# A change to a kernel

A Trainium2 kernel in Tile for eight cores. Each change is traced through the code before it is run; then its result is given, and at the end why.

## The inputs

From the reference program:

~~~python
kernel_name = 'mk_decoder_postln_d1_seqx_r8_4365b9'
~~~

The reference program's inputs, by name, type and shape, before any split over the cores:

~~~text
x: bfloat16 [8, 128, 128]
ctx_1024: bfloat16 [8, 77, 128]
L0_attn_w_qkv: bfloat16 [128, 3072]
L0_attn_w_conv: bfloat16 [16, 1, 13, 1]
L0_attn_w_fc: bfloat16 [1024, 128]
L0_attn_b_fc: bfloat16 [128]
L0_ffn_gate_w: bfloat16 [128, 8]
L0_ffn_w1: bfloat16 [8, 128, 512]
L0_ffn_b1: bfloat16 [8, 512]
L0_ffn_w2: bfloat16 [8, 512, 128]
L0_ffn_b2: bfloat16 [8, 128]
~~~

## The kernel

This version passes the check below.

~~~python
from concourse import mybir
import concourse.bass as bass
from concourse.libnrt import PhysicalAddress
from concourse.replica_groups import get_dma_mask_from_physical, logical_to_physical_core_id
F32 = mybir.dt.float32
F32R = mybir.dt.float32r
BF = mybir.dt.bfloat16
U32 = mybir.dt.uint32
ALU = mybir.AluOpType
ACTF = mybir.ActivationFunctionType
AX = mybir.AxisListType
PSUM = bass.MemoryType.PSUM
ET = mybir.EngineType
def input_shard_spec():
    ax = ("core_a", "core_b", "hbm")
    return {"x": (ax, None, None), "ctx_1024": (ax, None, None)}
def kernel(tc, ins, outs):
    nc = tc.nc
    with tc.tile_pool(name="sb", bufs=1) as sb, tc.tile_pool(name="pv", bufs=1, space=PSUM) as pvp, tc.tile_pool(
        name="ps", bufs=1, space=PSUM
    ) as psp:
        with tc.manual_schedule(engines={ET.PE, ET.DVE, ET.Activation, ET.Pool, ET.SP}):
            body(tc, nc, ins, outs, sb, pvp, psp)
def body(tc, nc, ins, outs, sb, pvp, psp):
    x = ins["x"].rearrange("o t d -> (o t) d")
    ctx = ins["ctx_1024"].rearrange("o t d -> (o t) d")
    wqkv = ins["L0_attn_w_qkv"]
    wconv = ins["L0_attn_w_conv"].rearrange("h a k b -> h (a k b)")
    wfc = ins["L0_attn_w_fc"]
    bfc = ins["L0_attn_b_fc"]
    gate = ins["L0_ffn_gate_w"]
    w1 = ins["L0_ffn_w1"]
    b1 = ins["L0_ffn_b1"]
    w2 = ins["L0_ffn_w2"]
    b2 = ins["L0_ffn_b2"]
    out = outs[0]
    V, S, G, T, Y = nc.vector, nc.scalar, nc.gpsimd, nc.tensor, nc.sync
    def st(shape, dt, name):
        return sb.tile(shape, dt, name=name)
    def ps(shape, name, slot):
        return psp.tile(shape, F32, name=name, tag=slot)
    def q32(k):
        return slice(32 * k, 32 * k + 32)
    def bc4(t):
        return t[:].rearrange("p (o j) -> p o j", o=1).to_broadcast([128, 4, 32])
    def free(later, earlier):
        tc.declare_no_dep(later.ins, earlier.ins, reason="both only read PSUM")
    def row3(ap):
        return ap.rearrange("p (n o) -> p n o", o=1)
    def last_bc(ap, n, k):
        return ap.rearrange("p (n o) -> p n o", o=1).to_broadcast([128, n, k])
    x_sb = st([128, 128], BF, "x_sb")
    Y.dma_start(out=x_sb[:], in_=x[:, :])
    wq = st([128, 1024], BF, "wq")
    S.dma_start(out=wq[:], in_=wqkv[:, 0:1024])
    wc_sb = st([16, 13], BF, "wc_sb")
    Y.dma_start(out=wc_sb[:], in_=wconv[:, :])
    wk = st([128, 1024], BF, "wk")
    Y.dma_start(out=wk[:], in_=wqkv[:, 1024:2048])
    wv = st([128, 1024], BF, "wv")
    Y.dma_start(out=wv[:], in_=wqkv[:, 2048:3072])
    wfc_sb = st([128, 8, 128], BF, "wfc_sb")
    Y.dma_start(out=wfc_sb[:], in_=wfc.rearrange("(c p) o -> p c o", p=128))
    ctx_sb = st([77, 128], BF, "ctx_sb")
    Y.dma_start(out=ctx_sb[:], in_=ctx[:, :])
    bfc_sb = st([128, 1], BF, "bfc_sb")
    Y.dma_start(out=bfc_sb[:], in_=bfc.rearrange("(d o) -> d o", o=1))
    gate_sb = st([128, 8], BF, "gate_sb")
    Y.dma_start(out=gate_sb[:], in_=gate[:, :])
    b1_sb = st([128, 8, 128], BF, "b1_sb")
    b2_sb = st([128, 8, 128], BF, "b2_sb")
    eye3 = st([128, 288], BF, "eye3")
    klBD = st([128, 8, 2, 32], F32, "klBD")
    qlBD = st([128, 8, 128], F32R, "qlBD")
    uBD = st([128, 8, 128], F32R, "uBD")
    wtile = st([128, 512], BF, "wtile")
    V.memset(wtile[:], 0.0)
    def fill(p, *cols):
        for n in cols:
            T.matmul(p[:, 0:n], lhsT=wtile[:, 0:128], rhs=wtile[:, 0:n], start=True, stop=True)
    def warm(name, slot, *cols):
        fill(ps([128, 512], name, slot), *cols)
    G.memset(eye3[:], 0.0)
    G.affine_select(out=eye3[:, 0:128], in_=eye3[:, 0:128], compare_op=ALU.not_equal, fill=1.0, base=0,
                    pattern=[[-1, 128]], channel_multiplier=1)
    G.affine_select(out=eye3[:, 160:288], in_=eye3[:, 160:288], compare_op=ALU.not_equal, fill=1.0, base=-127,
                    pattern=[[1, 128]], channel_multiplier=1)
    V.memset(klBD[:], 0.0)
    V.reduce_max(out=eye3[:, 128:160], in_=eye3[:, 0:128].rearrange("p (m l) -> p m l", l=4), axis=AX.X)
    V.memset(qlBD[:].bitcast(F32), 0.0)
    idf = st([128, 128], F32, "idf")
    V.tensor_copy(idf[:], eye3[:, 0:128])
    iq = st([128, 32], F32, "iq")
    iq35 = st([128, 32], F32, "iq35")
    iq6 = st([128, 32], F32, "iq6")
    iq275 = st([128, 32], F32, "iq275")
    i35, i6875, i275 = bc4(iq35), bc4(iq6), bc4(iq275)
    bones = st([128, 4, 32], F32, "bones")
    qsum = st([128, 4], F32, "qsum")
    aTI = st([128, 4, 64], F32, "aTI")
    onesf = st([1, 128], F32, "onesf")
    def small_consts():
        V.reduce_sum(out=qsum[:], in_=idf[:].rearrange("p (a b) -> p a b", a=4), axis=AX.X)
        V.reduce_sum(out=iq[:], in_=idf[:].rearrange("p (a b) -> p b a", a=4), axis=AX.X)
        V.tensor_scalar(iq35[:], iq[:], -3.5, None, ALU.mult)
        V.tensor_scalar(iq6[:], iq[:], 0.6875, None, ALU.mult)
        V.tensor_scalar(iq275[:], iq[:], 2.75, None, ALU.mult)
        V.tensor_copy(aTI[:, :, 32:64], bc4(iq))
        V.memset(onesf[:], 1.0)
    G.memset(uBD[:].bitcast(F32), 0.0)
    zero = st([128, 1024], BF, "zero")
    G.memset(zero[:].bitcast(F32), 0.0)
    G.memset(b1_sb[:].bitcast(F32), 0.0)
    G.memset(b2_sb[:].bitcast(F32), 0.0)
    mhalf = st([128, 1], F32, "mhalf")
    G.memset(mhalf[:], -0.5)
    euler = st([128, 1], F32, "euler")
    G.memset(euler[:], 2.718281828459045)
    onesb = st([128, 128], BF, "onesb")
    G.memset(onesb[:], 0.0)
    G.memset(onesb[0:1, :], 1.0)
    wpad = st([16, 256], F32, "wpad")
    G.memset(wpad[:], 0.0)
    idr = st([128, 128], F32R, "idr")
    G.tensor_copy(idr[:], eye3[:, 0:128])
    wpad_d = nc.dram_tensor("wpad_d", [16, 256], F32)
    tmat = st([128, 16, 128], F32, "tmat")
    cproj = st([128, 128], BF, "cproj")
    ctxP = st([128, 128], BF, "ctxP")
    ctxTr = st([128, 128], F32R, "ctxTr")
    ctxc = st([128, 128], F32R, "ctxc")
    ind4 = st([128, 4, 128], BF, "ind4")
    EPSC = (128 * 1e-5) ** 0.5
    epsc = st([1, 1], F32, "epsc")
    c1 = st([128, 128], F32R, "c1")
    bfcb = st([128, 128], BF, "bfcb")
    def pool_consts():
        G.tensor_copy(wpad[:, 121:134], wc_sb[:, ::-1])
        G.tensor_scalar(wpad[:, 127:128], wpad[:, 127:128], 1.0, None, ALU.add)
        Y.dma_start(out=wpad_d[:, :], in_=wpad[:])
        Y.dma_start(out=b1_sb[0:4], in_=b1.rearrange("e (c f) -> c e f", c=4))
        Y.dma_start(out=b2_sb[0:1], in_=b2.rearrange("(o e) d -> o e d", o=1))
        G.tensor_copy(bones[:], last_bc(qsum[:], 4, 32))
        G.tensor_scalar(cproj[:], idf[:], -1.0 / 128, None, ALU.add)
        G.memset(ctxP[:], 0.0)
        G.memset(ctxTr[:].bitcast(F32), 0.0)
        G.memset(ctxc[:].bitcast(F32), 0.0)
        G.memset(epsc[:], EPSC)
    def banks(n, name, bank):
        return pvp.tile([128, n, 512], F32, name=name, tag=name, offset=2048 * bank)
    sim2 = banks(1, "sim2", 0)
    warm("warm0", "s3", 512, 512, 512, 512)
    xt_ps = ps([128, 288], "xt_ps", "s0")
    T.matmul(xt_ps[:], lhsT=x_sb[:], rhs=eye3[:], start=True, stop=True)
    warm("warm1", "s3", 512, 512)
    xlhi = st([128, 32], BF, "xlhi")
    V.tensor_copy(xlhi[:], xt_ps[:, 128:160])
    xllo = st([128, 32], BF, "xllo")
    V.tensor_tensor(xllo[:], xt_ps[:, 128:160], xlhi[:], op=ALU.subtract)
    small_consts()
    pool_consts()
    xt = st([128, 128], BF, "xt")
    S.copy(xt[:], xt_ps[:, 0:128])
    xtr = st([128, 128], BF, "xtr")
    S.copy(xtr[:], xt_ps[:, 160:288])
    kl_ps = ps([128, 8, 32], "kl_ps", "s1")
    ql_ps = ps([128, 8, 32], "ql_ps", "s2")
    for p, w in ((ql_ps, wq), (kl_ps, wk)):
        for c in range(8):
            T.matmul(p[:, c, :], lhsT=w[:, c * 128 : (c + 1) * 128], rhs=xlhi[:], start=True, stop=False)
            T.matmul(p[:, c, :], lhsT=w[:, c * 128 : (c + 1) * 128], rhs=xllo[:], start=False, stop=True)
    qlT = st([128, 8, 32], F32, "qlT")
    V.tensor_scalar(qlT[:], ql_ps[:], 1.0 / 32, None, ALU.mult)
    ck0 = S.activation(klBD[0:64, :, 0, :], kl_ps[0:64], ACTF.Copy, scale=0.25)
    ck1 = V.tensor_scalar(klBD[64:128, :, 1, :], kl_ps[64:128], 0.25, None, ALU.mult)
    free(ck1, ck0)
    kT = st([128, 8, 128], F32R, "kT")
    qT = st([128, 8, 128], F32R, "qT")
    v_sb = st([128, 1024], F32R, "v_sb")
    def proj_mm(name, w, rhs, hf, slot):
        p = ps([128, 4, 128], f"{name}{hf}", slot)
        for c in range(4):
            T.matmul(p[:, c, :], lhsT=w[:, (hf * 4 + c) * 128 : (hf * 4 + c + 1) * 128], rhs=rhs, start=True, stop=True)
        return p
    def v_mm(hf, slot):
        p = ps([128, 512], f"v{hf}", slot) if isinstance(slot, str) else slot
        T.matmul(p[:], lhsT=xt[:], rhs=wv[:, hf * 512 : hf * 512 + 512], start=True, stop=True)
        return p
    k0 = proj_mm("kT", wk, xt[:], 0, "s3")
    for c in range(8):
        T.matmul(sim2[q32(c % 4), 0, (c // 4) * 64 : (c // 4) * 64 + 64], lhsT=qlT[:, c, :],
                 rhs=klBD[:, c].rearrange("p e j -> p (e j)"), start=True, stop=True)
    s2 = sim2[:, 0, 0:128].rearrange("p (g j) -> p g j", j=32)
    mx2 = st([128, 4], F32, "mx2")
    V.tensor_reduce(mx2[:], s2, axis=AX.X, op=ALU.max)
    a_A = st([128, 4, 32], F32, "a_A")
    V.tensor_tensor(a_A[:], s2, last_bc(mx2[:], 4, 32), op=ALU.subtract)
    k1 = proj_mm("kT", wk, xt[:], 1, "s0")
    for e in range(2):
        dst = qlBD[64 * e : 64 * e + 64].rearrange("p (g b) (t e i) -> p g (b t) e i", b=2, t=2, e=2)[:, :, 0::3, e, :]
        S.activation(dst, ql_ps[64 * e : 64 * e + 64].rearrange("p (g b) i -> p g b i", b=2), ACTF.Copy, scale=1.0 / 32)
    S.copy(kT[:, 0:4, :], k0[:])
    S.activation(a_A[:], a_A[:], ACTF.Exp)
    S.copy(kT[:, 4:8, :], k1[:])
    al_ps = ps([128, 512], "al_ps", "s1")
    fill(al_ps, 512)
    p3 = ps([128, 4, 128], "sim3", "s2")
    def sim3_mm(lo, hi):
        for g in range(lo, hi):
            for b in range(2):
                T.matmul(p3[:, g, :], lhsT=qlBD[:, 2 * g + b, :], rhs=kT[:, 2 * g + b, :], start=b == 0, stop=b == 1)
    sim3_mm(0, 2)
    qp0 = proj_mm("qT", wq, xtr[:], 0, "s3")
    S.copy(qT[:, 0:4, :], qp0[:])
    kl8 = st([128, 8, 64], F32R, "kl8")
    G.tensor_scalar(kl8[:], klBD[:].rearrange("p c e j -> p c (e j)"), 0.125, None, ALU.mult)
    sm2 = st([128, 4], F32, "sm2")
    V.reduce_sum(out=sm2[:], in_=a_A[:], axis=AX.X)
    V.reciprocal(sm2[:], sm2[:])
    an = st([128, 4, 32], F32, "an")
    V.tensor_tensor(an[:], a_A[:], last_bc(sm2[:], 4, 32), op=ALU.mult)
    sim3_mm(2, 4)
    T.matmul(al_ps[:, 0:128], lhsT=bones[:].rearrange("p r j -> p (r j)"), rhs=an[:].rearrange("p g j -> p (g j)"),
             start=True, stop=True)
    V.transpose(aTI[:, :, 0:32], an[:])
    mine = st([128, 1], F32, "mine")
    V.reduce_max(out=mine[:], in_=al_ps[:, 0:128], axis=AX.X)
    every = st([1, 32], F32, "every")
    with tc.collective(replica_groups=[list(range(8))], shared_outs=[every[:]], sems=1) as cc:
        (recv,) = cc.sems
        inc = cc.remote_dma_broadcast_einops(every[:], mine[0:128:32, :], remote_sem=recv, repeat="R p f -> S f (R p)")
        cc.wait_inc(recv, inc, acquire=[every[:]])
    grid = [(r, g) for r in range(4) for g in range(4)]
    ss = banks(4, "ss", 0)
    for r, g in grid:
        T.matmul(ss[q32(g), r, 64:128], lhsT=aTI[q32(r), g, 0:32], rhs=aTI[q32(r), g, :], start=True, stop=True)
    qp1 = proj_mm("qT", wq, xtr[:], 1, "s0")
    X = st([128, 4, 64], F32, "X0")
    S.copy(X[:], ss[:, :, 64:128])
    S.copy(qT[:, 4:8, :], qp1[:])
    ba_ps = ps([128, 4, 32], "ba_ps", "s3")
    for g, r in grid:
        T.matmul(ba_ps[q32(r), g, :], lhsT=aTI[q32(r), g, 0:32], rhs=aTI[q32(r), g, 0:32], start=True, stop=True)
    r0 = [banks(2, "r0a", 0), banks(2, "r0b", 2)]
    for g, r in grid:
        T.matmul(r0[g // 2][q32(r), g % 2, 0:64], lhsT=X[q32(g), r, 0:32], rhs=X[q32(g), r, :], start=True, stop=True)
    nm3 = st([128, 4], F32, "nm3")
    sm3 = st([128, 4], F32, "sm3")
    a3 = st([128, 4, 128], F32, "a3")
    V.tensor_reduce(nm3[:], p3[:], axis=AX.X, op=ALU.max, negate=True)
    XA = st([128, 4, 64], F32, "XA")
    V.tensor_scalar(XA[:, :, 32:64], an[:], -3.5, None, ALU.mult)
    V.tensor_scalar(XA[:, :, 0:32], ba_ps[:], -3.5, None, ALU.mult)
    c2 = st([128, 128], F32R, "c2")
    iota8 = st([128, 8], F32, "iota8")
    gatef = st([128, 8], F32, "gatef")
    wfs = st([128, 8], F32, "wfs")
    wtr = st([128, 8, 64], F32, "wtr")
    G.memset(ind4[:].bitcast(F32), 0.0)
    G.affine_select(out=ind4[:], in_=ind4[:], compare_op=ALU.not_equal, fill=1.0, base=0,
                    pattern=[[-1, 4], [0, 128]], channel_multiplier=1)
    G.iota(iota8[:], pattern=[[1, 8]], base=0, channel_multiplier=0, allow_small_or_imprecise_dtypes=True)
    G.tensor_copy(gatef[:], gate_sb[:])
    def wtr_half(n):
        G.tensor_tensor(wtr[:, :, 0:n], wtr[:, :, 0:n], wtr[:, :, n : 2 * n], op=ALU.add)
    w1_sb = st([128, 8, 512], BF, "w1_sb")
    w2_sb = st([128, 8, 4, 128], BF, "w2_sb")
    G.tensor_copy(tmat[0:1, :, 0:1], row3(every[:, 0:16]))
    Y.dma_start(out=tmat[:], in_=bass.AP(wpad_d, 0, [[1, 128], [256, 16], [1, 128]]))
    G.tensor_copy(w1_sb[0:1, :, 0:1], row3(every[:, 0:8]))
    G.tensor_copy(w2_sb[0:1, :, 0, 0:1], row3(every[:, 0:8]))
    for hf in range(2):
        e4 = slice(hf * 4, hf * 4 + 4)
        Y.dma_start(out=w1_sb[:, e4, :], in_=w1[e4].rearrange("e d f -> d e f"))
        Y.dma_start(out=w2_sb[:, e4], in_=w2[e4].rearrange("e (c f) o -> f e c o", c=4))
    land = nc.dram_tensor("land", [1024, 128], BF)
    G.tensor_tensor(zero[0:1, 0:1], zero[0:1, 0:1], every[:, 0:1], op=ALU.mult)
    Y.dma_start(out=land[:, :].rearrange("(p a) d -> p (a d)", p=128), in_=zero[:])
    G.tensor_copy(bfcb[:], bfc_sb[:].to_broadcast([128, 128]))
    G.tensor_tensor(wtr[:], wfc_sb[:, :, 0:64], wfc_sb[:, :, 64:128], op=ALU.add)
    for n in (32, 16, 8, 4, 2):
        wtr_half(n)
    G.tensor_tensor(row3(wfs[:]), wtr[:, :, 0:1], wtr[:, :, 1:2], op=ALU.add)
    G.tensor_scalar(wfs[:], wfs[:], 1.0 / 128, None, ALU.mult)
    for g in range(4):
        S.activation(a3[:, g, :], p3[:, g, :], ACTF.Exp, bias=nm3[:, g : g + 1], accum_out=sm3[:, g : g + 1])
    T.matmul(al_ps[:, 128:160], lhsT=onesf[:], rhs=every[:], start=True, stop=True)
    hold = {"a3t": ps([128, 512], "a3t_ps", "s2")}
    p1 = ps([128, 16, 32], "sim1", "s3")
    def sim1_mm(lo, hi):
        for c in range(lo, hi):
            T.matmul(p1[:, 2 * c : 2 * c + 2, :].rearrange("p e j -> p (e j)"), lhsT=qT[:, c, :], rhs=kl8[:, c, :],
                     start=True, stop=True)
    sim1_mm(0, 4)
    vp0 = v_mm(0, "s0")
    sim1_mm(4, 8)
    fill(hold["a3t"], 512)
    sc = st([128, 4], F32, "sc")
    al, na4, a84 = (sc[:, k : k + 1] for k in range(1, 4))
    V.reduce_max(out=sc[:, 0:1], in_=al_ps[:, 128:160], axis=AX.X)
    V.reciprocal(al, sc[:, 0:1])
    Y84 = st([128, 4, 32], F32, "Y84")
    P84 = st([128, 4, 32], F32, "P84")
    S.activation(a84, al, ACTF.Copy, scale=0.84375)
    S.activation(Y84[:], X[:, :, 0:32], ACTF.Copy, scale=a84)
    S.activation(P84[:], X[:, :, 32:64], ACTF.Copy, scale=0.84375)
    S.copy(v_sb[:, 0:512], vp0[:])
    mx1 = st([128, 16], F32, "mx1")
    a1 = st([128, 16, 32], F32, "a1")
    a3r = st([128, 4, 128], F32R, "a3r")
    a3t = st([128, 4, 128], F32R, "a3t")
    sm1 = st([128, 16], F32, "sm1")
    a1n = st([128, 16, 32], F32, "a1n")
    A = st([128, 4, 128], F32R, "A")
    wff = st([128, 8, 128], F32R, "wff")
    f_B = st([128, 4, 128], F32, "f_B")
    def a3t_mm(lo, hi):
        for g in range(lo, hi):
            T.matmul(hold["a3t"][:, g * 128 : g * 128 + 128], lhsT=a3r[:, g, :], rhs=idr[:], start=True, stop=True)
    def u_mm(lo, hi):
        if lo == 0:
            hold["u"] = ps([128, 8, 64], "u_ps", "s1")
        for c in range(lo, hi):
            T.matmul(hold["u"][:, c, :], lhsT=v_sb[:, c * 128 : (c + 1) * 128],
                     rhs=a3t[:, c // 2, (c % 2) * 64 : (c % 2) * 64 + 64], start=True, stop=True)
    def f_mm(lo, hi):
        if lo == 0:
            hold["f"] = ps([128, 4, 128], "pf", "s2")
        for r in range(lo, hi):
            for b in range(2):
                T.matmul(hold["f"][:, r, :], lhsT=uBD[:, r + 4 * b, :], rhs=wff[:, r + 4 * b, :], start=b == 0, stop=b == 1)
    def at_mm(lo, hi):
        for g in range(lo, hi):
            for r in range(4):
                c, e = 4 * (g // 2) + r, g % 2
                T.matmul(hold["at3" if g == 3 else "at"][q32(r), g * 128 : g * 128 + 128], lhsT=a1n[:, 2 * c + e, :], rhs=tmat[:, 2 * c + e, :],
                         start=True, stop=True)
    def consts(k):
        if k == 0:
            cx_ps = hold["cx"] = hold["w"]
            T.matmul(cx_ps[:, 0:77], lhsT=ctx_sb[:], rhs=eye3[0:77, 0:77], start=True, stop=True)
            S.copy(ctxP[:, 0:77], cx_ps[:, 0:77])
            G.tensor_copy(ctxTr[:, 0:77], ctxP[:, 0:77])
        elif k == 1:
            T.matmul(hold["cx"][0:77, 128:256], lhsT=ctxP[:, 0:77], rhs=cproj[:], start=True, stop=True)
        else:
            S.copy(ctxc[0:77, :], hold["cx"][0:77, 128:256])
    def c1_init():
        c1_ps = hold["c1"]
        T.matmul(c1_ps[:, 0:128], lhsT=xt[:], rhs=cproj[:], start=True, stop=False)
        T.matmul(c1_ps[:, 0:128], lhsT=bfcb[:], rhs=cproj[:], start=False, stop=False)
    def u_evac():
        prev = None
        for b in range(2):
            for e in range(2):
                t = 2 * b + e
                cur = (V.tensor_copy if e else S.copy)(uBD[64 * e : 64 * e + 64, 4 * b : 4 * b + 4, 32 * t : 32 * t + 32],
                                                       hold["u"][64 * e : 64 * e + 64, 4 * b : 4 * b + 4, 32 * e : 32 * e + 32])
                if prev is not None:
                    free(cur, prev)
                prev = cur
    def gapA(it):
        if it == 1:
            fill(hold["a3t"], 512, 512)
        elif it == 2:
            c1_init()
            hold["at"] = ps([128, 512], "at_ps", "s3")
            fill(hold["at"], 512, 512)
        elif it == 3:
            u_mm(5, 8)
            fill(hold["at"], 512)
        elif it == 4:
            at_mm(2, 3)
            f_mm(0, 1)
        elif it == 5:
            f_mm(2, 4)
    def gapB(it):
        if it == 0:
            hold["v1"] = v_mm(1, "s0")
            fill(hold["a3t"], 512, 512)
        elif it == 1:
            a3t_mm(0, 4)
            hold["c1"] = ps([128, 129], "c1_ps", "s0")
            T.matmul(hold["c1"][:, 128:129], lhsT=onesf[:], rhs=epsc[:], start=True, stop=True)
        elif it == 2:
            u_mm(0, 5)
            fill(hold["at"], 512)
        elif it == 3:
            at_mm(0, 2)
        elif it == 4:
            f_mm(1, 2)
        elif it == 5:
            hold["at3"] = ps([128, 512], "at3_ps", "s1")
            at_mm(3, 4)
            S.copy(A[:, 3, :], hold["at3"][:, 384:512])
            hold["w"] = ps([128, 512], "warm2", "s2")
    def sideS2(it):
        if it == 0:
            V.tensor_scalar(na4, al, -0.25, None, ALU.mult)
            V.tensor_tensor(hold["Gh0"][:], Y84[:], i35, op=ALU.add)
            V.reciprocal(sm3[:], sm3[:])
            for g in range(4):
                S.activation(a3r[:, g, :], a3[:, g, :], ACTF.Copy, scale=sm3[:, g : g + 1])
            G.tensor_tensor(wff[:], wfc_sb[:], last_bc(wfs[:], 8, 128), op=ALU.subtract)
            V.reduce_max(out=mx1[:, 0:8], in_=p1[:, 0:8, :], axis=AX.X)
        elif it == 1:
            V.tensor_tensor(a1[:], p1[:], last_bc(mx1[:], 16, 32), op=ALU.subtract)
            S.activation(a1[:], a1[:], ACTF.Exp)
        elif it == 2:
            V.reduce_sum(out=sm1[:], in_=a1[:], axis=AX.X)
        elif it == 3:
            u_evac()
        elif it == 4:
            S.preload_act_table(ACTF.Gelu_apprx_tanh)
        elif it == 5:
            S.activation(f_B[:], hold["f"][:], ACTF.Copy, scale=al)
            S.copy(A[:, 0:3, :], hold["at"][:, 0:384].rearrange("p (g t) -> p g t", g=3))
    def sideS1(it):
        if it == 1:
            S.copy(v_sb[:, 512:1024], hold["v1"][:])
            V.reduce_max(out=mx1[:, 8:16], in_=p1[:, 8:16, :], axis=AX.X)
        elif it == 2:
            S.copy(a3t[:], hold["a3t"][:].rearrange("p (g t) -> p g t", g=4))
        elif it == 3:
            V.reciprocal(sm1[:], sm1[:])
            G.tensor_tensor(a1n[:], a1[:], last_bc(sm1[:], 16, 32), op=ALU.mult)
    Gm = None
    for it in range(6):
        last = it == 5
        D = st([128, 4, 32], F32, f"D{it % 2}")
        Tn = st([128, 4, 64], F32, f"Tn{it % 2}")
        Xn = st([128, 4, 64], F32, f"X{(it + 1) % 2}")
        Gn = st([128, 4, 32], F32, f"G{(it + 1) % 2}")
        Gh = st([128, 4, 32], F32, f"Gh{it % 2}")
        lo = 32 if last else 0
        if it == 0:
            hold["Gh0"] = Gh
            for k in range(2):
                V.scalar_tensor_tensor(Tn[:, 2 * k : 2 * k + 2], r0[k][:, :, 0:64], al, XA[:, 2 * k : 2 * k + 2],
                                       op0=ALU.mult, op1=ALU.add)
            for k in range(2):
                V.scalar_tensor_tensor(D[:, 2 * k : 2 * k + 2], Tn[:, 2 * k : 2 * k + 2, 0:32], al, i275[:, 0:2],
                                       op0=ALU.mult, op1=ALU.add)
        else:
            s1 = [banks(2, f"s1a{it}", 0), banks(2, f"s1b{it}", 2)]
            for g, r in grid:
                T.matmul(s1[g // 2][q32(r), g % 2, 0:64], lhsT=Gm[q32(g), r, :], rhs=X[q32(g), r, :], start=True, stop=True)
            if not last:
                V.scalar_tensor_tensor(Gh[:], X[:, :, 0:32], 0.84375, i35, op0=ALU.mult, op1=ALU.add)
            sideS1(it)
            gapA(it)
            for k in range(2):
                V.scalar_tensor_tensor(D[:, 2 * k : 2 * k + 2], s1[k][:, :, 0:32], 0.25, i6875[:, 0:2], op0=ALU.mult,
                                       op1=ALU.add)
            S.copy(Tn[:, 0:2, lo:64], s1[0][:, :, lo:64])
            V.tensor_copy(Tn[:, 2:4, lo:64], s1[1][:, :, lo:64])
        s2 = banks(4, f"s2_{it}", 0)
        for g in range(4):
            for r in range(4):
                T.matmul(s2[q32(g), r, 128 + lo : 192], lhsT=D[q32(r), g, :], rhs=Tn[q32(r), g, lo:64], start=True, stop=True)
        sideS2(it)
        gapB(it)
        if it == 0:
            V.scalar_tensor_tensor(Gn[:], s2[:, :, 128:160], na4, Gh[:], op0=ALU.mult, op1=ALU.add)
            V.scalar_tensor_tensor(Xn[:, :, 0:32], s2[:, :, 128:160], na4, Y84[:], op0=ALU.mult, op1=ALU.add)
            V.scalar_tensor_tensor(Xn[:, :, 32:64], s2[:, :, 160:192], -0.25, P84[:], op0=ALU.mult, op1=ALU.add)
        else:
            if not last:
                V.tensor_tensor(Gn[:], Gh[:], s2[:, :, 128:160], op=ALU.subtract)
            V.scalar_tensor_tensor(Xn[:, :, lo:64], X[:, :, lo:64], 0.84375, s2[:, :, 128 + lo : 192], op0=ALU.mult,
                                   op1=ALU.subtract)
        X, Gm = Xn, Gn
    XP = X
    zf_ps = [banks(2, "zfa", 0), banks(2, "zfb", 2)]
    for g, r in grid:
        T.matmul(zf_ps[g // 2][q32(r), g % 2, 0:128], lhsT=XP[q32(g), r, 32:64], rhs=f_B[q32(g), r, :], start=True, stop=True)
    ZF = st([128, 4, 128], F32R, "ZF")
    for k in range(2):
        V.tensor_copy(ZF[:, k, :], zf_ps[0][:, k, 0:128])
        S.copy(ZF[:, 2 + k, :], zf_ps[1][:, k, 0:128])
    fill(hold["w"], 512)
    consts(0)
    c1_ps = hold["c1"]
    for g in (0, 2, 1, 3):
        T.matmul(c1_ps[:, 0:128], lhsT=A[:, g, :], rhs=ZF[:, g, :], start=False, stop=g == 3)
    ybk = [banks(1, f"y{hf}", hf)[:, 0, :] for hf in range(2)]
    yps = {e: ybk[e % 2][:, e // 2 * 128 : e // 2 * 128 + 128] for e in range(4)}
    hps = {}
    def y_bank(hf):
        T.matmul(ybk[hf][:, 0:256].rearrange("p (e d) -> p e d", e=2), lhsT=onesb[:], rhs=b2_sb[:, hf:4:2, :], start=True,
                 stop=True)
    def h_bank(e, ap):
        hps[e] = ap
    def b1_pre(e):
        T.matmul(hps[e].rearrange("p (c t) -> p c t", c=4), lhsT=b1_sb[:, e, :], rhs=ind4[:], start=True, stop=False)
    h_bank(0, banks(1, "hp0", 2)[:, 0, :])
    h_bank(1, banks(1, "hp1", 3)[:, 0, :])
    junk = st([128, 129], F32, "junk")
    ms = st([128, 1], F32, "ms")
    S.activation(junk[:], c1_ps[:], ACTF.Square, scale=128 ** -0.5, accum_out=ms[:])
    consts(1)
    consts(2)
    V.tensor_copy(c1[:], c1_ps[:, 0:128])
    rs1 = st([128, 1], F32, "rs1")
    G.tensor_tensor(rs1[:], ms[:], mhalf[:], op=ALU.pow)
    fill(ybk[0], 512)
    y_bank(0)
    fill(ybk[1], 512)
    fill(hps[0], 512)
    b1_pre(0)
    dg1 = st([128, 128], F32R, "dg1")
    V.tensor_scalar(dg1[:], idf[:], rs1[:], None, ALU.mult)
    r2_ps = ps([128, 129], "r2_ps", "s2")
    r2t_ps = ps([128, 128], "r2t_ps", "s0")
    T.matmul(r2t_ps[:], lhsT=c1[:], rhs=dg1[:], start=True, stop=True)
    x1T = st([128, 128], F32R, "x1T")
    V.tensor_copy(x1T[:], r2t_ps[:])
    T.matmul(r2_ps[:, 128:129], lhsT=onesf[:], rhs=epsc[:], start=True, stop=True)
    T.matmul(r2_ps[:, 0:128], lhsT=dg1[:], rhs=c1[:], start=True, stop=False)
    hT_ps = ps([128, 128], "hT_ps", "s3")
    T.matmul(hT_ps[:], lhsT=ctxTr[:], rhs=x1T[:], start=True, stop=True)
    ga = st([128, 128], F32R, "ga")
    S.activation(ga[:], hT_ps[:], ACTF.Gelu_apprx_tanh)
    fill(hps[1], 512)
    T.matmul(r2_ps[:, 0:128], lhsT=ga[:], rhs=ctxc[:], start=False, stop=True)
    T.matmul(r2t_ps[:], lhsT=ctxc[:], rhs=ga[:], start=False, stop=True, skip_group_check=True)
    for e, ap in ((2, lambda: ps([128, 512], "hp2", "s1")[:]), (4, lambda: ps([128, 512], "hp4", "s3")[:])):
        h_bank(e, ap())
    for e in (1, 2, 4):
        b1_pre(e)
    def ln_stats(src, tag):
        bst = st([128, 6], F32, "bst" + tag)
        V.bn_stats(out=bst[:], in_=src)
        bag = st([128, 2], F32, "bag" + tag)
        V.bn_aggr(out=bag[:], in_=bst[:])
        rs = st([128, 1], F32, "rs" + tag)
        V.tensor_scalar(bag[:, 1:2], bag[:, 1:2], 1e-5, None, ALU.add)
        G.tensor_tensor(rs[:], bag[:, 1:2], mhalf[:], op=ALU.pow)
        return bag, rs
    ms2 = st([128, 1], F32, "ms2")
    S.activation(junk[:], r2_ps[:], ACTF.Square, scale=128 ** -0.5, accum_out=ms2[:])
    S.preload_act_table(ACTF.Gelu)
    V.tensor_copy(c2[:], r2_ps[:, 0:128])
    rs2 = st([128, 1], F32, "rs2")
    G.tensor_tensor(rs2[:], ms2[:], mhalf[:], op=ALU.pow)
    c2T = st([128, 128], F32, "c2T")
    V.tensor_copy(c2T[:], r2t_ps[:])
    dg2 = st([128, 128], F32R, "dg2")
    V.tensor_scalar(dg2[:], idf[:], rs2[:], None, ALU.mult)
    lg_ps = ps([128, 8], "lg_ps", "s0")
    T.matmul(lg_ps[:], lhsT=c2T[:], rhs=gatef[:], start=True, stop=True)
    lg = st([128, 8], F32, "lg")
    V.tensor_copy(lg[:], lg_ps[:])
    mx8 = st([128, 8], F32, "mx8")
    V.max(out=mx8[:], in_=lg[:])
    h_bank(5, ps([128, 512], "hp5", "s2")[:])
    b1_pre(5)
    x2t_ps = ybk[1][:, 256:384]
    T.matmul(x2t_ps, lhsT=c2[:], rhs=dg2[:], start=True, stop=True)
    x2T = st([128, 128], BF, "x2T")
    V.tensor_copy(x2T[:], x2t_ps)
    h_bank(3, ps([128, 512], "hp3", "s0")[:])
    b1_pre(3)
    ix8 = st([128, 8], U32, "ix8")
    ld = st([128, 8], F32, "ld")
    V.tensor_scalar(ld[:], lg[:], mx8[:, 0:1], rs2[:], ALU.subtract, ALU.mult)
    V.max_index(out=ix8[:], in_max=mx8[:], in_values=lg[:])
    x2 = st([128, 128], F32, "x2")
    V.tensor_scalar(x2[:], c2[:].bitcast(F32), rs2[:], None, ALU.mult)
    ixf = st([128, 1], F32, "ixf")
    V.tensor_copy(ixf[:], ix8[:, 0:1])
    ee = st([128, 8], F32, "ee")
    es = st([128, 1], F32, "es")
    ew = st([128, 1], F32, "ew")
    gt = st([128, 8], F32, "gt")
    S.activation(ee[:], ld[:], ACTF.Tanh, scale=-0.5)
    V.tensor_scalar(ee[:], ee[:], 1.0, None, ALU.add)
    V.reciprocal(ee[:], ee[:])
    V.reduce_sum(out=es[:], in_=ee[:], axis=AX.X)
    V.tensor_scalar(es[:], es[:], 2.0, -8.0, ALU.mult, ALU.add)
    V.reciprocal(ew[:], es[:])
    V.tensor_scalar(gt[:], iota8[:], ixf[:], ew[:], ALU.is_equal, ALU.mult)
    he = {}
    def w1_mm(e):
        for c in range(4):
            T.matmul(hps[e][:, c * 128 : c * 128 + 128], lhsT=w1_sb[:, e, c * 128 : (c + 1) * 128], rhs=x2T[:], start=False,
                     stop=c == 3)
        he[e] = sb.tile([128, 4, 128], BF, name=f"he{e}")
        S.activation(he[e][:], hps[e].rearrange("p (c t) -> p c t", c=4), ACTF.Gelu)
    acc = [x2, None]
    def w2_mm(e):
        y = yps[e]
        for c in range(4):
            T.matmul(y, lhsT=he[e][:, c, :], rhs=w2_sb[:, e, c, :], start=False, stop=c == 3, skip_group_check=True)
        nacc = st([128, 128], F32, f"acc{e}")
        k = e % 2
        if acc[k] is None:
            V.tensor_scalar(nacc[:], y, gt[:, e : e + 1], None, ALU.mult)
        else:
            V.scalar_tensor_tensor(nacc[:], y, gt[:, e : e + 1], acc[k][:], op0=ALU.mult, op1=ALU.add)
        acc[k] = nacc
    for e in range(4):
        w1_mm(e)
        if e == 3:
            y_bank(1)
    for e in range(4, 8):
        if e >= 6:
            h_bank(e, banks(1, f"hp{e}", e - 4)[:, 0, :])
            b1_pre(e)
        w1_mm(e)
        if e in (5, 6):
            w2_mm(e - 5)
    w2_mm(2)
    w2_mm(3)
    for e, slot in ((4, "s1"), (5, "s0"), (6, "s3"), (7, "s2")):
        yps[e] = ps([128, 128], f"y{e}", slot)[:]
        T.matmul(yps[e], lhsT=onesb[:], rhs=b2_sb[:, e, :], start=True, stop=True)
        w2_mm(e)
    r3 = st([128, 128], F32, "r3")
    V.tensor_tensor(r3[:], acc[0][:], acc[1][:], op=ALU.add)
    bag3, rs3 = ln_stats(r3[:], "3")
    o = st([128, 128], BF, "o")
    V.tensor_scalar(o[:], r3[:], bag3[:, 0:1], rs3[:], ALU.subtract, ALU.mult)
    with tc.collective(replica_groups=[list(range(8))], shared_outs=[land[:, :]], sems=1) as cc:
        (recv,) = cc.sems
        for arm in tc.SwitchCoreId([ET.Pool]):
            rank = arm.logical % 8
            base = arm.logical - rank
            phys = [logical_to_physical_core_id(base + q, arm.node_id_4) for q in range(8)]
            pa = PhysicalAddress.from_phys(phys[0], node_id=arm.node_id_4)
            masks = [get_dma_mask_from_physical(phys[q], phys[0]) for q in range(8)]
            cc.remote_dma(land[rank * 128 : rank * 128 + 128, :], o[:], remote_sem=recv, pid=pa.pnc, routing_id=pa.rid,
                          dma_engine_mask=masks[rank])
            if rank == 0:
                cc.wait_inc(recv, sum(m.bit_count() for m in masks), acquire=[land[:, :]])
    Y.dma_start(out=out.rearrange("r p f -> (r p) f"), in_=land[:, :])
~~~

## The check

Each version is built for the chip and then run in the instruction-level simulator with its race detector on. The run must end, and the outputs must be finite and agree with the reference within bounds. A version can fail by a data race, a semaphore race, a deadlock, NaN or inf, wrong values, a read of memory that it has not written, or a refusal by the build. The simulator fills memory that was never written with NaN and refuses most reads of bytes that still belong to an earlier tile. Tile gives a tile its slot at its first write; tiles of one tag take their slots in the order in which the code first writes them, while other ready work may be reordered; a deadlock over slots is found when the kernel is built. The race detector takes semaphore waits and drains, with what follows from them, as order. Queue order serves between TensorE's matmuls and transposes, except in the row-tile case below; on another engine it does not order a compute instruction's write after an earlier compute instruction's read, whatever the distance. It also counts as data races, when nothing orders them, two engines on one PSUM bank and 32-partition quadrant, reads included; two matmuls from different row tiles of one tiling mode into one bank and quadrant; and two Pool instructions in which different Q7 cores both read or both write the same 16 partitions, the cores being counted from each operand's start partition. A wait on an engine's compute instruction covers its earlier compute instructions. Most reads of SBUF or PSUM bytes last written under another tensor's name are refused, padding included.

## Change 1, to the kernel above

~~~diff
--- before.py
+++ after.py
@@ -51,12 +51,12 @@
         return ap.rearrange("p (n o) -> p n o", o=1).to_broadcast([128, n, k])
     x_sb = st([128, 128], BF, "x_sb")
     Y.dma_start(out=x_sb[:], in_=x[:, :])
+    wk = st([128, 1024], BF, "wk")
+    S.dma_start(out=wk[:], in_=wqkv[:, 1024:2048])
     wq = st([128, 1024], BF, "wq")
-    S.dma_start(out=wq[:], in_=wqkv[:, 0:1024])
+    Y.dma_start(out=wq[:], in_=wqkv[:, 0:1024])
     wc_sb = st([16, 13], BF, "wc_sb")
     Y.dma_start(out=wc_sb[:], in_=wconv[:, :])
-    wk = st([128, 1024], BF, "wk")
-    Y.dma_start(out=wk[:], in_=wqkv[:, 1024:2048])
     wv = st([128, 1024], BF, "wv")
     Y.dma_start(out=wv[:], in_=wqkv[:, 2048:3072])
     wfc_sb = st([128, 8, 128], BF, "wfc_sb")
@@ -65,6 +65,8 @@
     Y.dma_start(out=ctx_sb[:], in_=ctx[:, :])
     bfc_sb = st([128, 1], BF, "bfc_sb")
     Y.dma_start(out=bfc_sb[:], in_=bfc.rearrange("(d o) -> d o", o=1))
+    b16 = st([128, 4], BF, "b16")
+    Y.dma_start(out=b16[:], in_=b1[6].rearrange("(c p) -> p c", p=128))
     gate_sb = st([128, 8], BF, "gate_sb")
     Y.dma_start(out=gate_sb[:], in_=gate[:, :])
     b1_sb = st([128, 8, 128], BF, "b1_sb")
@@ -164,16 +166,20 @@
     xtr = st([128, 128], BF, "xtr")
     S.copy(xtr[:], xt_ps[:, 160:288])
     kl_ps = ps([128, 8, 32], "kl_ps", "s1")
-    ql_ps = ps([128, 8, 32], "ql_ps", "s2")
-    for p, w in ((ql_ps, wq), (kl_ps, wk)):
-        for c in range(8):
-            T.matmul(p[:, c, :], lhsT=w[:, c * 128 : (c + 1) * 128], rhs=xlhi[:], start=True, stop=False)
-            T.matmul(p[:, c, :], lhsT=w[:, c * 128 : (c + 1) * 128], rhs=xllo[:], start=False, stop=True)
-    qlT = st([128, 8, 32], F32, "qlT")
-    V.tensor_scalar(qlT[:], ql_ps[:], 1.0 / 32, None, ALU.mult)
+    ql_ps = [ps([128, 4, 32], "qla_ps", "s2"), ps([128, 4, 32], "qlb_ps", "s0")]
+    def land_mm(p, w, cs):
+        for k, c in enumerate(cs):
+            T.matmul(p[:, k, :], lhsT=w[:, c * 128 : (c + 1) * 128], rhs=xlhi[:], start=True, stop=False)
+            T.matmul(p[:, k, :], lhsT=w[:, c * 128 : (c + 1) * 128], rhs=xllo[:], start=False, stop=True)
+    land_mm(kl_ps, wk, range(8))
+    land_mm(ql_ps[0], wq, range(4))
+    land_mm(ql_ps[1], wq, range(4, 8))
     ck0 = S.activation(klBD[0:64, :, 0, :], kl_ps[0:64], ACTF.Copy, scale=0.25)
     ck1 = V.tensor_scalar(klBD[64:128, :, 1, :], kl_ps[64:128], 0.25, None, ALU.mult)
     free(ck1, ck0)
+    qlT = st([128, 8, 32], F32, "qlT")
+    V.tensor_scalar(qlT[:, 0:4, :], ql_ps[0][:], 1.0 / 32, None, ALU.mult)
+    S.activation(qlT[:, 4:8, :], ql_ps[1][:], ACTF.Copy, scale=1.0 / 32)
     kT = st([128, 8, 128], F32R, "kT")
     qT = st([128, 8, 128], F32R, "qT")
     v_sb = st([128, 1024], F32R, "v_sb")
@@ -198,7 +204,7 @@
     k1 = proj_mm("kT", wk, xt[:], 1, "s0")
     for e in range(2):
         dst = qlBD[64 * e : 64 * e + 64].rearrange("p (g b) (t e i) -> p g (b t) e i", b=2, t=2, e=2)[:, :, 0::3, e, :]
-        S.activation(dst, ql_ps[64 * e : 64 * e + 64].rearrange("p (g b) i -> p g b i", b=2), ACTF.Copy, scale=1.0 / 32)
+        S.copy(dst, qlT[64 * e : 64 * e + 64].rearrange("p (g b) i -> p g b i", b=2))
     S.copy(kT[:, 0:4, :], k0[:])
     S.activation(a_A[:], a_A[:], ACTF.Exp)
     S.copy(kT[:, 4:8, :], k1[:])
@@ -234,13 +240,17 @@
     ss = banks(4, "ss", 0)
     for r, g in grid:
         T.matmul(ss[q32(g), r, 64:128], lhsT=aTI[q32(r), g, 0:32], rhs=aTI[q32(r), g, :], start=True, stop=True)
-    qp1 = proj_mm("qT", wq, xtr[:], 1, "s0")
+    p1 = ps([128, 16, 32], "sim1", "s3")
+    def sim1_mm(lo, hi):
+        for c in range(lo, hi):
+            T.matmul(p1[:, 2 * c : 2 * c + 2, :].rearrange("p e j -> p (e j)"), lhsT=qT[:, c, :], rhs=kl8[:, c, :],
+                     start=True, stop=True)
+    sim1_mm(0, 4)
+    ba_ps = ps([128, 4, 32], "ba_ps", "s0")
+    for g, r in grid:
+        T.matmul(ba_ps[q32(r), g, :], lhsT=aTI[q32(r), g, 0:32], rhs=aTI[q32(r), g, 0:32], start=True, stop=True)
     X = st([128, 4, 64], F32, "X0")
     S.copy(X[:], ss[:, :, 64:128])
-    S.copy(qT[:, 4:8, :], qp1[:])
-    ba_ps = ps([128, 4, 32], "ba_ps", "s3")
-    for g, r in grid:
-        T.matmul(ba_ps[q32(r), g, :], lhsT=aTI[q32(r), g, 0:32], rhs=aTI[q32(r), g, 0:32], start=True, stop=True)
     r0 = [banks(2, "r0a", 0), banks(2, "r0b", 2)]
     for g, r in grid:
         T.matmul(r0[g // 2][q32(r), g % 2, 0:64], lhsT=X[q32(g), r, 0:32], rhs=X[q32(g), r, :], start=True, stop=True)
@@ -251,9 +261,12 @@
     XA = st([128, 4, 64], F32, "XA")
     V.tensor_scalar(XA[:, :, 32:64], an[:], -3.5, None, ALU.mult)
     V.tensor_scalar(XA[:, :, 0:32], ba_ps[:], -3.5, None, ALU.mult)
+    mx1 = st([128, 16], F32, "mx1")
+    V.reduce_max(out=mx1[:, 0:8], in_=p1[:, 0:8, :], axis=AX.X)
     c2 = st([128, 128], F32R, "c2")
     iota8 = st([128, 8], F32, "iota8")
     gatef = st([128, 8], F32, "gatef")
+    b16f = st([128, 4], F32, "b16f")
     wfs = st([128, 8], F32, "wfs")
     wtr = st([128, 8, 64], F32, "wtr")
     G.memset(ind4[:].bitcast(F32), 0.0)
@@ -261,6 +274,7 @@
                     pattern=[[-1, 4], [0, 128]], channel_multiplier=1)
     G.iota(iota8[:], pattern=[[1, 8]], base=0, channel_multiplier=0, allow_small_or_imprecise_dtypes=True)
     G.tensor_copy(gatef[:], gate_sb[:])
+    G.tensor_copy(b16f[:], b16[:])
     def wtr_half(n):
         G.tensor_tensor(wtr[:, :, 0:n], wtr[:, :, 0:n], wtr[:, :, n : 2 * n], op=ALU.add)
     w1_sb = st([128, 8, 512], BF, "w1_sb")
@@ -282,30 +296,23 @@
         wtr_half(n)
     G.tensor_tensor(row3(wfs[:]), wtr[:, :, 0:1], wtr[:, :, 1:2], op=ALU.add)
     G.tensor_scalar(wfs[:], wfs[:], 1.0 / 128, None, ALU.mult)
-    for g in range(4):
+    def a3_exp(g):
         S.activation(a3[:, g, :], p3[:, g, :], ACTF.Exp, bias=nm3[:, g : g + 1], accum_out=sm3[:, g : g + 1])
+    a3_exp(0)
+    a3_exp(1)
     T.matmul(al_ps[:, 128:160], lhsT=onesf[:], rhs=every[:], start=True, stop=True)
-    hold = {"a3t": ps([128, 512], "a3t_ps", "s2")}
-    p1 = ps([128, 16, 32], "sim1", "s3")
-    def sim1_mm(lo, hi):
-        for c in range(lo, hi):
-            T.matmul(p1[:, 2 * c : 2 * c + 2, :].rearrange("p e j -> p (e j)"), lhsT=qT[:, c, :], rhs=kl8[:, c, :],
-                     start=True, stop=True)
-    sim1_mm(0, 4)
-    vp0 = v_mm(0, "s0")
-    sim1_mm(4, 8)
-    fill(hold["a3t"], 512)
+    qp1 = proj_mm("qT", wq, xtr[:], 1, "s0")
+    fill(al_ps, 512, 512, 512, 512)
     sc = st([128, 4], F32, "sc")
-    al, na4, a84 = (sc[:, k : k + 1] for k in range(1, 4))
-    V.reduce_max(out=sc[:, 0:1], in_=al_ps[:, 128:160], axis=AX.X)
-    V.reciprocal(al, sc[:, 0:1])
+    mx, al, na4, a84 = (sc[:, k : k + 1] for k in range(4))
+    V.reduce_max(out=mx, in_=al_ps[:, 128:160], axis=AX.X)
+    V.reciprocal(al, mx)
+    S.copy(qT[:, 4:8, :], qp1[:])
+    a3_exp(2)
+    a3_exp(3)
     Y84 = st([128, 4, 32], F32, "Y84")
     P84 = st([128, 4, 32], F32, "P84")
-    S.activation(a84, al, ACTF.Copy, scale=0.84375)
-    S.activation(Y84[:], X[:, :, 0:32], ACTF.Copy, scale=a84)
-    S.activation(P84[:], X[:, :, 32:64], ACTF.Copy, scale=0.84375)
-    S.copy(v_sb[:, 0:512], vp0[:])
-    mx1 = st([128, 16], F32, "mx1")
+    hold = {}
     a1 = st([128, 16, 32], F32, "a1")
     a3r = st([128, 4, 128], F32R, "a3r")
     a3t = st([128, 4, 128], F32R, "a3t")
@@ -361,7 +368,8 @@
                 prev = cur
     def gapA(it):
         if it == 1:
-            fill(hold["a3t"], 512, 512)
+            hold["v1"] = v_mm(1, "s1")
+            fill(hold["a3t"], 512)
         elif it == 2:
             c1_init()
             hold["at"] = ps([128, 512], "at_ps", "s3")
@@ -376,8 +384,10 @@
             f_mm(2, 4)
     def gapB(it):
         if it == 0:
-            hold["v1"] = v_mm(1, "s0")
-            fill(hold["a3t"], 512, 512)
+            hold["v0"] = v_mm(0, "s0")
+            sim1_mm(4, 8)
+            hold["a3t"] = ps([128, 512], "a3t_ps", "s2")
+            fill(hold["a3t"], 512)
         elif it == 1:
             a3t_mm(0, 4)
             hold["c1"] = ps([128, 129], "c1_ps", "s0")
@@ -396,14 +406,17 @@
             hold["w"] = ps([128, 512], "warm2", "s2")
     def sideS2(it):
         if it == 0:
+            S.activation(a84, al, ACTF.Copy, scale=0.84375)
+            S.activation(Y84[:], X[:, :, 0:32], ACTF.Copy, scale=a84)
+            S.activation(P84[:], X[:, :, 32:64], ACTF.Copy, scale=0.84375)
             V.tensor_scalar(na4, al, -0.25, None, ALU.mult)
+            V.reciprocal(sm3[:], sm3[:])
             V.tensor_tensor(hold["Gh0"][:], Y84[:], i35, op=ALU.add)
-            V.reciprocal(sm3[:], sm3[:])
             for g in range(4):
                 S.activation(a3r[:, g, :], a3[:, g, :], ACTF.Copy, scale=sm3[:, g : g + 1])
             G.tensor_tensor(wff[:], wfc_sb[:], last_bc(wfs[:], 8, 128), op=ALU.subtract)
-            V.reduce_max(out=mx1[:, 0:8], in_=p1[:, 0:8, :], axis=AX.X)
         elif it == 1:
+            S.copy(v_sb[:, 512:1024], hold["v1"][:])
             V.tensor_tensor(a1[:], p1[:], last_bc(mx1[:], 16, 32), op=ALU.subtract)
             S.activation(a1[:], a1[:], ACTF.Exp)
         elif it == 2:
@@ -417,7 +430,7 @@
             S.copy(A[:, 0:3, :], hold["at"][:, 0:384].rearrange("p (g t) -> p g t", g=3))
     def sideS1(it):
         if it == 1:
-            S.copy(v_sb[:, 512:1024], hold["v1"][:])
+            S.copy(v_sb[:, 0:512], hold["v0"][:])
             V.reduce_max(out=mx1[:, 8:16], in_=p1[:, 8:16, :], axis=AX.X)
         elif it == 2:
             S.copy(a3t[:], hold["a3t"][:].rearrange("p (g t) -> p g t", g=4))
@@ -583,10 +596,15 @@
     he = {}
     def w1_mm(e):
         for c in range(4):
-            T.matmul(hps[e][:, c * 128 : c * 128 + 128], lhsT=w1_sb[:, e, c * 128 : (c + 1) * 128], rhs=x2T[:], start=False,
-                     stop=c == 3)
+            T.matmul(hps[e][:, c * 128 : c * 128 + 128], lhsT=w1_sb[:, e, c * 128 : (c + 1) * 128], rhs=x2T[:], start=e == 6,
+                     stop=e == 6 or c == 3)
         he[e] = sb.tile([128, 4, 128], BF, name=f"he{e}")
-        S.activation(he[e][:], hps[e].rearrange("p (c t) -> p c t", c=4), ACTF.Gelu)
+        pre = hps[e].rearrange("p (c t) -> p c t", c=4)
+        if e == 6:
+            hb = st([128, 4, 128], F32, "hb")
+            V.tensor_tensor(hb[:], pre, last_bc(b16f[:], 4, 128), op=ALU.add)
+            pre = hb[:]
+        S.activation(he[e][:], pre, ACTF.Gelu)
     acc = [x2, None]
     def w2_mm(e):
         y = yps[e]
@@ -606,6 +624,7 @@
     for e in range(4, 8):
         if e >= 6:
             h_bank(e, banks(1, f"hp{e}", e - 4)[:, 0, :])
+        if e == 7:
             b1_pre(e)
         w1_mm(e)
         if e in (5, 6):
~~~

### Trace

1. Hunks in order.
 - `wk` now loads on the S queue before `wq`, and `wq` moves to Y.
 - New `b16` [128,4] is loaded from `b1[6]`.
 - `ql_ps` is split into `qla_ps` (tag s2) and `qlb_ps` (tag s0), with `kl_ps` (s1) computed first. `qlT` is written in two halves, by V and S.
 - `qlBD` is filled from `qlT` instead of PSUM.
 - `p1` (s3) and `sim1_mm(0, 4)` move up. `ba_ps` goes from s3 to s0, and `qp1` (s0) moves down.
 - `mx1[:, 0:8]` moves up, and `b16f` is a new Pool copy.
 - The `a3_exp` calls split two and two around the al section. `fill(al_ps, 512, 512, 512, 512)` is new, and `a3t` (s2) is allocated later.
 - `v1` goes to s1 in `gapA(1)`, and `v0` to s0 in `gapB(0)` with `sim1_mm(4, 8)`.
 - Y84, P84 and a84 move into `sideS2(0)`, and the `v_sb` copies swap places.
 - Expert 6 gets its bias through `hb` on V, with start=True in `w1_mm` and no `b1_pre`.

2. Loads. `wq` and `wk` keep their shapes and column ranges, and only the issuing queue differs. `b16[p, c]` holds b1[6, c*128+p]: 512 single elements, the kind of pattern that costs one descriptor per element. Four per partition is far below 65,535 per engine. Cost, not correctness, is what changes here.

3. The ql split. Does s0 come free for `qlb_ps`? Its earlier tile is `xt_ps`, read by V (`xlhi`, `xllo`) and S (`xt`, `xtr`). All four precede it in the code, and none depends on `qlb_ps`. For c=4, k=0 the matmul writes `p[:, 0, :]`, and c=7 writes `p[:, 3, :]`; the S activation puts the tile in `qlT[:, 4:8, :]`, so indices match. c=0 and c=3 go the same way through V into `qlT[:, 0:4, :]`. Each c opens with start=True and closes before the next c starts, so a bank-wide bit clear hurts no open sum.

4. `S.copy(dst, qlT[64 * e : 64 * e + 64]...)` reads all eight c values, already scaled by 1/32. The source view is p g b i, as before. Both halves are written earlier, under the name `qlT`. `klBD` is still filled by `ck0` and `ck1`. Values agree with the old ones.

5. Slots, walked per tag in first-write order.
 - s0: xt_ps, qlb_ps, kT1, ba_ps, qT1, v0, c1_ps. `ba_ps` waits for the S copy of `k1`; `qp1` waits for V's `XA[:, :, 0:32]`; `v0` waits for `S.copy(qT[:, 4:8, :], qp1[:])`; `c1_ps` in `gapB(1)` waits for the `v0` copy in `sideS1(1)`. Each release is issued earlier in program order than the next first write.
 - s1: kl_ps, al_ps, v1, u_ps. `v1` in `gapA(1)` follows V's `reduce_max` of `al_ps`. `u_ps` in `gapB(2)` follows the `v1` copy in `sideS2(1)`.
 - s2: qla_ps, sim3, a3t. `a3t` waits for `a3_exp(3)`, which stands on S before the loop.
 - s3: warm0, warm1, kT0, qT0, sim1, at_ps. `at_ps` in `gapA(2)` follows the `a1` subtraction in `sideS2(1)`.
 No tile waits for something issued after it, so no slot cycle appears.

6. `p1` moved up: `sim1_mm(0, 4)` reads `qT[:, 0:4, :]`, copied by S from `qp0` earlier, and `kl8`, written by Pool before the collective. `mx1[:, 0:8]` reads c = 0..3, just written. `sim1_mm(4, 8)` comes in `gapB(0)`, after `qT[:, 4:8, :]`, and before `mx1[:, 8:16]`. V's read and the later PE writes share a bank, but they are one tile, and Tile serialises them.

7. The al section, in the new program order:
 - `T.matmul(al_ps[:, 128:160], lhsT=onesf[:], rhs=every[:], start=True, stop=True)`
 - `qp1 = proj_mm(...)`, which writes s0
 - `fill(al_ps, 512, 512, 512, 512)`
 - `V.reduce_max(out=mx, in_=al_ps[:, 128:160], axis=AX.X)`
 - `V.reciprocal(al, mx)`
 Does the fill touch the columns that hold the broadcast of `every`? `fill` runs `T.matmul(p[:, 0:n], lhsT=wtile[:, 0:128], rhs=wtile[:, 0:n], start=True, stop=True)`. With n=512 the output is `al_ps[:, 0:512]`, the whole bank, and 128:160 lies inside it.

8. What do those matmuls write? `V.memset(wtile[:], 0.0)` is the only write to `wtile`, so the product is 0. With start=True the output overwrites rather than adds; the Trainium skill's PSUM page says a first_mm matmul clears the bits of its zero region and writes its output directly. A start=False might have added zero harmlessly, but that is not what `fill` has. All four passes leave zeros over 128:160.

9. Could V read before the fill? The fill precedes `reduce_max` in the traced code, so the dependency is a read after the last write of those bytes. Matmuls on PE also complete in program order. V therefore waits for the fourth pass and reads zeros. The earlier `fill(al_ps, 512)` stood before its two data matmuls, so it destroyed nothing; this one stands between the writer and the reader. Columns 0:128 were already consumed by `mine`.

10. Consequence: `mx` = 0 on all 128 partitions, and `V.reciprocal(al, mx)` gives inf. At it=0 `Tn` is r0 * al + XA, which is infinite or, where r0 is zero, NaN. `D` multiplies by al again. The `D` by `Tn` matmuls sum infinities of mixed sign, since `Tn` keeps the signs of r0 and XA is negative. `a84`, `Y84`, `na4` and `f_B` also take al. Non-finite values follow on every schedule.

11. Remaining places. `Y84` moved: `hold["Gh0"]` is assigned before `sideS2(0)`, and `a84` is written just before it is used as scale. `hold["a3t"]` is set in `gapB(0)` before `gapA(1)` fills it. `v_sb[:, 0:512]` and `v_sb[:, 512:1024]` are both written before `u_mm(0, 5)` in `gapB(2)`.

12. Expert 6: four start=True matmuls into separate columns of `hp6` accumulate nothing later, so the missing `b1_pre` is made good by `hb` = h + b1[6, c*128+p]. `V.tensor_tensor` has one PSUM input and one SBUF input, which is legal. `hb` adds 2 KiB per partition, with no sign of a space limit. Expert 7 still gets its `b1_pre`.

13. Weighing: the slot order and the moved tiles hold, and no unordered pair was found. The certain fault is the zero fill over `al_ps[:, 128:160]` ahead of its only reader, whose reciprocal becomes infinite at once. The forecast is inf, then NaN, along the way.

Verdict before the run: it produces NaN or inf (chance of passing: 3 in 100).

### Result

The version produced NaN or inf.

~~~text
concourse.bass_interp.WorkerFailure: Worker process crashed during simulation: 1 (exit code 1), 2 (exit code 1), 3 (exit code 1), 4 (exit code 1), 5 (exit code 1), 6 (exit code 1), 7 (exit code 1), 8 (exit code 1)
Worker 1 raised bass_rust.NonfiniteError: sc_433 has 128 nonfinite elements, 100%
(The other workers' errors are in this exception's `raised`, and on stderr.)
~~~

## Trying a fix

Steps 7 to 10 found this fault. In worker 1's message, `sc_433` with 128 nonfinite elements, 100%, fits the [128, 1] column `al`, infinite on every partition. The four zero passes can precede the matmul that writes `al_ps[:, 128:160]`; other printed fills already precede their data.

~~~diff
--- before.py
+++ after.py
@@ -301,7 +301,7 @@
     a3_exp(0)
     a3_exp(1)
+    fill(al_ps, 512, 512, 512, 512)
     T.matmul(al_ps[:, 128:160], lhsT=onesf[:], rhs=every[:], start=True, stop=True)
     qp1 = proj_mm("qT", wq, xtr[:], 1, "s0")
-    fill(al_ps, 512, 512, 512, 512)
     sc = st([128, 4], F32, "sc")
     mx, al, na4, a84 = (sc[:, k : k + 1] for k in range(4))
~~~

The broadcast of `every` becomes the last write to columns 128:160, so `reduce_max` reads it and the reciprocal is finite. The fills now wait for the read behind `mine`, which is earlier in the code, and add no tile or space. The slot order stays as traced. What remains is a fault hidden behind the first, in the regrouped `sim1`, the split `qlT` or expert 6; none was found in them. Chance of passing: 88 in 100.

The patched version passed the check.

The run confirms that the patch cures the fault: `every` now reaches `al_ps[:, 128:160]` after the last pass, and its reader stays ordered behind it. It gives up only the passes' place behind the broadcast matmul and `qp1`. Fills of columns 0:128 alone, already read for `mine`, would be another mend, untested. The moved tiles, the split `ql_ps` and expert 6's bias passed together, none alone, and the patched version was not run on a chip.

## Why change 1 failed

The deciding rule is in the Trainium skill's PSUM page: a first_mm matmul overwrites its output and does not add. Before the change, the only `fill(al_ps, 512)` stood ahead of both data matmuls, so its zeros were replaced before anything read them.

A chip would be harmed too: the zeros come from the instructions' own order and data, and the reciprocal of zero then feeds the whole iteration (not run there).

The trace in hindsight. The forecast was right, and for the true cause. Steps 7 to 9 decided it: the 512-column width, the zero operand, the overwrite, and the reader placed after it.

Step 10 is false in "sum infinities of mixed sign": `ss` and `r0` are products of softmax values and 0/1 identity entries, so r0 is never negative, and the finite XA, which is nowhere positive, cannot turn an infinity. `Tn` and `D` are therefore +inf, or NaN where r0 is exactly 0. The verdict did not need this.

Step 1 is also wrong that the `v_sb` copies swap places: the 0:512 copy moved from before the loop into `sideS1(1)`, and the 512:1024 copy from there into `sideS2(1)`; step 11 does not rest on it.

The patched version's pass agrees with steps 3 to 6, 11 and 12 for this check: slots, the split `ql_ps`, moved copies and expert 6's bias all stand in it unchanged.

To carry over. When a filler matmul with start=True is added to a live PSUM tile, compare its column range with every result in that bank still to be read. Where they overlap, place it before that result is written or after its last reader. Disjoint columns are enough only while no accumulation group is open in the bank and quadrants it writes and no later start=False matmul is still to add to an earlier result there, since start=True clears the written-bits there.
